# A change to a kernel

A Trainium2 kernel in raw Bass. Each change is traced through the code before it is run; then its result is given, and at the end why.

## The inputs

From the reference program:

~~~python
kernel_name = 'mk_seq_postln_d1_jaxref_r4_10acc4'
_drawn_inputs = setup_inputs
def setup_inputs(seed: int=0):
    np.random.seed(seed)
    _w = jnp.asarray
    def _L0_attn_setup():
        import jax, jax.numpy as jnp
        import numpy as np
        D_MODEL = 256
        D_STATE = 16
        D_CONV = 4
        EXPAND = 2
        D_INNER = EXPAND * D_MODEL
        DT_RANK = D_MODEL // 16
        BATCH = 4
        SEQ = 512
        key = jax.random.key(seed)
        ks = jax.random.split(key, 9)
        s = lambda k, shape, sc: jax.random.normal(k, shape, jnp.float32) * sc
        x = s(ks[0], (BATCH, SEQ, D_MODEL), 1.0)
        W_in = s(ks[1], (2 * D_INNER, D_MODEL), D_MODEL ** (-0.5))
        conv_w = s(ks[2], (D_INNER, D_CONV), D_CONV ** (-0.5))
        conv_b = s(ks[3], (D_INNER,), 0.02)
        W_xproj = s(ks[4], (DT_RANK + 2 * D_STATE, D_INNER), D_INNER ** (-0.5))
        W_dt = s(ks[5], (D_INNER, DT_RANK), DT_RANK ** (-0.5))
        b_dt = jax.random.uniform(ks[6], (D_INNER,), jnp.float32, -4.0, -1.0)
        A_log = jnp.log(jnp.tile(jnp.arange(1, D_STATE + 1, dtype=jnp.float32), (D_INNER, 1)))
        D_skip = jnp.ones((D_INNER,), jnp.float32)
        W_out = s(ks[7], (D_MODEL, D_INNER), D_INNER ** (-0.5))
        return dict(x=x, W_in=W_in, conv_w=conv_w, conv_b=conv_b, W_xproj=W_xproj, W_dt=W_dt, b_dt=b_dt, A_log=A_log, D_skip=D_skip, W_out=W_out)
    _L0_attn_in = _L0_attn_setup()
    def _L0_ffn_setup():
        import jax, jax.numpy as jnp
        import numpy as np
        DIM = 256
        HIDDEN = 768
        SCALE = 1.0 / 127.0
        def _dequant(w_int, dtype):
            return w_int.astype(dtype) * jnp.asarray(SCALE, dtype)
        key = jax.random.key(seed)
        k_x, k_g, k_u, k_d = jax.random.split(key, 4)
        x = jax.random.normal(k_x, (4, 512, DIM), dtype=jnp.float32)
        w_gate = jax.random.randint(k_g, (HIDDEN, DIM), -127, 128, dtype=jnp.int32)
        w_up = jax.random.randint(k_u, (HIDDEN, DIM), -127, 128, dtype=jnp.int32)
        w_down = jax.random.randint(k_d, (DIM, HIDDEN), -127, 128, dtype=jnp.int32)
        return {'x': x, 'w_gate': w_gate, 'w_up': w_up, 'w_down': w_down}
    _L0_ffn_in = _L0_ffn_setup()
    _d = {'L0_attn_x': _L0_attn_in['x'], 'L0_attn_W_in': _L0_attn_in['W_in'], 'L0_attn_conv_w': _L0_attn_in['conv_w'], 'L0_attn_conv_b': _L0_attn_in['conv_b'], 'L0_attn_W_xproj': _L0_attn_in['W_xproj'], 'L0_attn_W_dt': _L0_attn_in['W_dt'], 'L0_attn_b_dt': _L0_attn_in['b_dt'], 'L0_attn_A_log': _L0_attn_in['A_log'], 'L0_attn_D_skip': _L0_attn_in['D_skip'], 'L0_attn_W_out': _L0_attn_in['W_out'], 'L0_ffn_w_gate': _L0_ffn_in['w_gate'], 'L0_ffn_w_up': _L0_ffn_in['w_up'], 'L0_ffn_w_down': _L0_ffn_in['w_down']}
    _x0 = _d['L0_attn_x']
    _d['L0_attn_x'] = jax.random.normal(jax.random.fold_in(jax.random.key(seed), 1), (8, 1024, 256), dtype=_x0.dtype)
    del _x0
    return _d
def setup_inputs(seed=0):
    import zlib
    import numpy as np
    out = dict(_drawn_inputs(seed))
    spreads = {'L0_attn_D_skip': (1.0, 0.2)}
    factors = {'L0_attn_conv_b': 4.852}
    for name, (base, spread) in spreads.items():
        noise = np.random.default_rng([zlib.crc32(name.encode()), seed]).standard_normal(out[name].shape)
        drawn = base * np.exp(spread * noise) if base else spread * noise
        out[name] = jnp.asarray(drawn.astype(out[name].dtype))
    for name, factor in factors.items():
        out[name] = (out[name] * factor).astype(out[name].dtype)
    return out
~~~

## The kernel

This version passes the check below.

~~~python
from contextlib import ExitStack
import concourse.bass as bass
from concourse import mybir
P = 128
T = 512
TB = T // P
TS = 32
DECAYS = 2
DM = 256
DI = 512
CB = DI // P
N = 16
R = 16
KW = 4
HD = 768
HB = HD // P
DH = DM // P
EPS = 1e-5
QUADS = CB * N // 4
STEPS = CB * N
EXP_LN_SET = "natural_log_exp_and_others"
ALU = mybir.AluOpType
ACT = mybir.ActivationFunctionType
F32 = mybir.dt.float32
I32 = mybir.dt.int32
PE_SIDE = {
    (0, 1): [("xi", 0)], (0, 3): [("xi", 1)], (1, 1): [("xi", 2)], (1, 3): [("xi", 3), ("turn", 3)],
    (2, 1): [("z", 0)], (2, 2): [("z", 1), ("out", 0)], (3, 1): [("z", 2)], (4, 1): [("z", 3)],
    (4, 3): [("out", 1), ("out", 2)], (5, 0): [("out", 3), ("xproj", 0)], (5, 3): [("x1T", 0)],
    (6, 0): [("dt", 0), ("dt", 1)], (6, 1): [("x1T", 1), ("dt", 2), ("dt", 3)], (6, 3): [("turn", 0)],
    (7, 1): [("gate", 0)], (7, 2): [("up", 0)], (8, 1): [("gate", 1)], (8, 3): [("up", 1)],
    (9, 1): [("gate", 2)], (9, 3): [("up", 2)], (10, 0): [("turn", 1)], (10, 1): [("up", 3)],
    (10, 2): [("gate", 3)], (11, 2): [("gate", 4)], (11, 3): [("up", 4)], (12, 1): [("gate", 5)],
    (12, 2): [("up", 5)], (13, 2): [("down", 0)], (13, 3): [("turn", 2), ("down", 1)],
    (14, 3): [("down", 2)], (15, 1): [("down", 3)],
}
ACT_SIDE = {
    (0, 1): [("xi", 0)], (0, 3): [("xi", 1)], (1, 0): [("y", 3)], (1, 1): [("xi", 2)],
    (2, 0): [("xi", 3)], (2, 1): [("z", 0)], (2, 2): [("z", 1)], (4, 0): [("z", 2)], (4, 1): [("z", 3)],
    (5, 0): [("y", 0)], (5, 2): [("xproj", 0)], (6, 0): [("x1T", 0)], (6, 1): [("x1T", 1)],
    (7, 2): [("tanh", 0)], (8, 2): [("tanh", 1)], (9, 0): [("y", 1)], (9, 3): [("tanh", 2)],
    (10, 2): [("tanh", 3)], (11, 2): [("tanh", 4)], (12, 2): [("tanh", 5)],
    (13, 0): [("y", 2), ("log", 0)], (14, 2): [("log", 1)],
}
SILU_QUAD = 4
SILU_ORDER = [
    ("side", 0), ("decay", 0), ("hT", 0), ("decay", 1), ("hT", 1), ("decay", 2), ("side", 1),
    ("decay", 3), ("side", 2), ("side", 3), ("u", 0), ("u", 1), ("hT", 2), ("u", 2), ("u", 3), ("hT", 3),
    ("sz", 0), ("hT", 4), ("sz", 1), ("sz", 2), ("sz", 3), ("decay", 4), ("side", 4), ("hT", 5),
    ("decay", 5), ("side", 5), ("hT", 6), ("side", 6), ("decay", 6), ("hT", 7), ("side", 7), ("decay", 7),
]
DVE_SIDE = {
    (0, 0): [("dt_half", 1)], (0, 2): [("conv", 0, 0)], (0, 3): [("conv", 0, 1)],
    (1, 0): [("conv", 1, 0)], (1, 2): [("conv", 1, 1)],
    (1, 3): [("conv", 2, 0), ("norm2", 0), ("conv", 2, 1)], (2, 0): [("skip", 3), ("conv", 3, 0)],
    (2, 1): [("conv", 3, 1)], (2, 3): [("r1", 0)], (4, 3): [("r1", 1), ("r1", 2)], (5, 0): [("r1", 3)],
    (5, 1): [("norm1", 0)], (6, 1): [("xb", 0), ("xb", 1)], (6, 3): [("xb", 2)], (7, 0): [("xb", 3)],
    (7, 1): [("skip", 0), ("min", 0)], (7, 3): [("gs", 0)], (8, 1): [("hid", 0)], (8, 3): [("gs", 1)],
    (9, 1): [("hid", 1)], (9, 3): [("gs", 2), ("hid", 2)], (10, 1): [("skip", 1)], (10, 3): [("gs", 3)],
    (11, 3): [("gs", 4)], (12, 0): [("hid", 3), ("hid", 4)], (12, 2): [("gs", 5)], (13, 0): [("hid", 5)],
    (13, 2): [("dt_half", 0)], (13, 3): [("r2", 0), ("min", 1)], (14, 0): [("skip", 2)],
    (14, 2): [("r2", 1)], (15, 3): [("r2", 2), ("r2", 3)],
}
RING = 3
DENSE = [
    ("xi", 0), ("xi", 1), ("xi", 2), ("xi", 3), ("turn", 3), ("z", 0), ("z", 1), ("out", 0), ("z", 2),
    ("z", 3), ("out", 1), ("out", 2), ("out", 3), ("xproj", 0), ("x1T", 0), ("dt", 0), ("dt", 1),
    ("x1T", 1), ("dt", 2), ("dt", 3), ("turn", 0), ("gate", 0), ("up", 0), ("gate", 1), ("up", 1),
    ("gate", 2), ("up", 2), ("turn", 1), ("up", 3), ("gate", 3), ("gate", 4), ("up", 4), ("gate", 5),
    ("up", 5), ("down", 0), ("turn", 2), ("down", 1), ("down", 2), ("down", 3),
]
HEAD = ("xi", "xproj", "dt")
TAIL = ("out", "x1T", "gate", "up", "down")
POOL_GATE = {2: 3, 8: 0, 11: 1, 15: 2}
POOL_NORM = {0: 1, 6: 0}
class Chunk:
    def __init__(self, row, half):
        self.row, self.half = row, half
    def __add__(self, d):
        return Chunk(self.row, self.half + d)
    @property
    def parity(self):
        return self.half % 2
    def count(self, per, i):
        return self.row * (2 * per) + (self.half * per + i)
    def tokens(self):
        return self.row * (2 * T) + self.half * T
def wait(eng, sem, value):
    if not isinstance(value, int) or value > 0:
        eng.wait_ge(sem, value)
def decay_slot(parity, i):
    return (i + parity * (STEPS % DECAYS)) % DECAYS
def decay_before(parity, i):
    return i - DECAYS
def ring_slot(what, i):
    return DENSE.index((what, i)) % RING
def in_chunk(item, kind):
    what, i = item
    if what in TAIL or item == ("turn", CB - 1):
        return kind != "first"
    return kind != "end" and (what not in HEAD or kind != "last")
def one_round_back(what, i, kind, kind_of_previous):
    at, chunks = DENSE.index((what, i)) - RING, 0
    while True:
        if at < 0:
            at, chunks, kind = at + len(DENSE), chunks - 1, kind_of_previous
        if chunks < -1 or kind is None:
            return None
        if in_chunk(DENSE[at], kind):
            return DENSE[at], chunks
        at -= RING
def mamba_ffn(nc, x, xT, W_inT, conv_w, conv_b, W_xT, W_dtT, b_dt, A_log, D_skip, W_outT,
              w_gT, w_uT, w_dT, out):
    ROWS = x.shape[0] // (2 * T)
    bc_dram = nc.dram_tensor("bc_scratch", [2 * N, T], F32, kind="Internal").ap()
    with ExitStack() as ctx:
        def sb(name, shape, dt=F32):
            return ctx.enter_context(nc.sbuf_tensor(name, shape, dt))
        def pb(name):
            return ctx.enter_context(nc.psum_tensor(name, [P, 512], F32))
        def sem(name):
            return ctx.enter_context(nc.semaphore(name))
        w_in = sb("w_in", [P, DH, 2 * DI])
        w_x = sb("w_x", [P, CB, R + 2 * N])
        w_dt = sb("w_dt", [R, DI])
        w_out = sb("w_out", [P, CB, DM])
        w_g = sb("w_g", [P, DH, HD])
        w_u = sb("w_u", [P, DH, HD])
        w_d = sb("w_d", [P, HB, DM])
        cw = sb("cw", [P, CB, KW])
        cbias = sb("cbias", [P, CB])
        bdt = sb("bdt", [P, CB])
        dsk = sb("dsk", [P, CB])
        a_neg = sb("a_neg", [P, CB, N])
        ident = sb("ident", [P, P])
        of_token = sb("of_token", [P, TS])
        half_neg = sb("half_neg", [P, TB])
        eps = sb("eps", [P, TB])
        spare = sb("spare", [P, 1])
        xt = sb("xt", [P, 2, DH, T])
        res = sb("res", [P, TB, DM])
        xi = sb("xi", [P, 2, KW - 1 + T])
        hist = sb("hist", [P, CB, KW - 1])
        acc = sb("acc", [P, CB, T])
        u = sb("u", [P, 2, CB, T])
        dt = sb("dt", [P, CB, T])
        dtu = sb("dtu", [P, CB, T])
        sz = sb("sz", [P, CB, T])
        b_all = sb("b_all", [P, N, T])
        c_col = sb("c_col", [P, 4, N])
        diag_c = sb("diag_c", [P, 4, N, TS])
        dbl = sb("dbl", [R + 2 * N, T])
        drive = sb("drive", [P, 4, 2, T])
        h = sb("h", [P, 2, T, 4])
        state = sb("state", [P, STEPS])
        hT = sb("hT", [P, 2, T])
        yt = sb("yt", [P, T])
        yg = sb("yg", [P, CB, T])
        hid = sb("hid", [P, HB, T])
        stats = sb("stats", [P, 2, TB, 6])
        mv = sb("mv", [P, 2, TB, 2])
        var = sb("var", [P, 2, TB])
        rstd = sb("rstd", [P, 2, TB])
        tp = [pb(f"tp{i}") for i in range(2)]
        yb = pb("yb")
        ring = [pb(f"ring{i}") for i in range(RING)]
        decay = [pb(f"decay{i}") for i in range(DECAYS)]
        def bank(what, i):
            return ring[ring_slot(what, i)]
        l_in = sem("l_in"); l_cv = sem("l_cv"); l_w = sem("l_w"); l_xt = [sem("l_xt0"), sem("l_xt1")]; l_res = sem("l_res")
        st_bc = sem("st_bc"); l_c = sem("l_c"); l_b = [sem(f"l_b{g}") for g in range(4)]
        st_out = sem("st_out")
        p_t = sem("p_t"); p_y = sem("p_y"); p_xi = sem("p_xi"); p_z = sem("p_z"); p_x = sem("p_x")
        p_dt = sem("p_dt"); p_turn = sem("p_turn"); p_out = sem("p_out"); p_x1T = sem("p_x1T")
        p_gate = sem("p_gate"); p_up = sem("p_up"); p_down = sem("p_down")
        a_da = sem("a_da"); a_ev = sem("a_ev"); a_xi = sem("a_xi"); a_u = sem("a_u"); a_z = sem("a_z")
        a_sz = sem("a_sz"); a_dbl = sem("a_dbl"); a_e = sem("a_e"); a_ln = sem("a_ln")
        a_y = sem("a_y"); a_x1T = sem("a_x1T"); a_th = sem("a_th"); a_set = sem("a_set")
        v_h = sem("v_h"); v_st = sem("v_st"); v_y = sem("v_y"); v_conv = sem("v_conv")
        v_xb = sem("v_xb"); v_mn = sem("v_mn"); v_dt = sem("v_dt"); v_dtu = sem("v_dtu")
        v_r1 = sem("v_r1"); v_s1 = sem("v_s1"); v_x1 = sem("v_x1"); v_gs = sem("v_gs")
        v_hid = sem("v_hid"); v_r2 = sem("v_r2"); v_s2 = sem("v_s2"); v_o = sem("v_o")
        v_set = sem("v_set")
        g_set = sem("g_set"); g_dr = sem("g_dr"); g_dc = sem("g_dc"); g_y = sem("g_y")
        g_n = [sem("g_n1"), sem("g_n2")]
        conv_loads = [
            (cw[:, :, :], conv_w.rearrange("(a p) n -> p a n", p=P)),
            (cbias[:, :], conv_b),
        ]
        loads = [
            (w_x[:, :, :], W_xT.rearrange("(a p) n -> p a n", p=P)),
            (w_dt[:, :], W_dtT),
            (bdt[:, :], b_dt),
            (a_neg[:, :, :], A_log.rearrange("(a p) n -> p a n", p=P)),
            (dsk[:, :], D_skip),
            (w_out[:, :, :], W_outT.rearrange("(a p) n -> p a n", p=P)),
            (w_g[:, :, :].bitcast(I32), w_gT.rearrange("(a p) n -> p a n", p=P)),
            (w_u[:, :, :].bitcast(I32), w_uT.rearrange("(a p) n -> p a n", p=P)),
            (w_d[:, :, :].bitcast(I32), w_dT.rearrange("(a p) n -> p a n", p=P)),
        ]
        ALL_LOADED = 16 * (1 + len(loads))
        SETUP_V = 4
        block = ctx.enter_context(nc.Block())
        @block.sync
        def _(eng):
            def load_xt(k):
                eng.dma_start(xt[:, k.parity, :, :],
                              xT[:, bass.ds(k.tokens(), T)].rearrange("(a p) t -> p a t", p=P))\
                   .then_inc(l_xt[k.parity], 16)
            def spread_bc(k, b_first=False):
                wait(eng, a_dbl, k.count(2, 2))
                eng.dma_start(bc_dram, dbl[R:R + 2 * N, :]).then_inc(st_bc, 16)
                wait(eng, st_bc, k.count(16, 16))
                if b_first:
                    for g in range(4):
                        load_b(g)
                for n in range(N):
                    g, s = n // 4, n % 4
                    eng.dma_start(c_col[s:P - 3 + s:4, g, :], bc_dram[N + n, :].rearrange("(b t) -> t b", t=TS),
                                  allow_slow_non_contiguous=True).then_inc(l_c, 16)
            def load_b(g):
                src = bc_dram[4 * g:4 * g + 4, :].rearrange("(o n) t -> o n t", o=1)
                eng.dma_start(b_all[:, 4 * g:4 * g + 4, :], src.to_broadcast([P, 4, T]))\
                   .then_inc(l_b[g], 16)
            def store(k):
                wait(eng, v_o, k.count(4, 4))
                eng.dma_start(out[bass.ds(k.tokens(), T), :].rearrange("(a p) d -> p a d", p=P),
                              res[:, :, :]).then_inc(st_out, 16)
            def load_res(k):
                wait(eng, st_out, k.count(16, 0))
                eng.dma_start(res[:, :, :],
                              x[bass.ds(k.tokens(), T), :].rearrange("(a p) d -> p a d", p=P))\
                   .then_inc(l_res, 16)
            def chunk(k, tail, head, more, late=True):
                if late:
                    store(k + -2)
                if tail:
                    load_res(k + -1)
                if head:
                    spread_bc(k + 1)
                if more:
                    if tail:
                        wait(eng, p_up, k.count(6, 0))
                    else:
                        wait(eng, p_z, k.count(4, 4))
                    load_xt(k + 2)
                if head:
                    for g in range(4):
                        wait(eng, g_dr, k.count(32, 24 + 2 * g + 2))
                        load_b(g)
            load_xt(Chunk(0, 0))
            for half in (slice(0, DI), slice(DI, 2 * DI)):
                eng.dma_start(w_in[:, :, half], W_inT[:, half].rearrange("(a p) n -> p a n", p=P))\
                   .then_inc(l_in if half.start == 0 else l_w, 16)
                if half.start == 0:
                    for dst, src in conv_loads:
                        eng.dma_start(dst, src).then_inc(l_cv, 16)
            for dst, src in loads:
                eng.dma_start(dst, src).then_inc(l_w, 16)
            load_xt(Chunk(0, 1))
            spread_bc(Chunk(0, 0), b_first=True)
            for half in range(2):
                chunk(Chunk(0, half), half == 1, True, True, False)
            with eng.Fori(1, ROWS - 1) as row:
                for half in range(2):
                    chunk(Chunk(row, half), True, True, True)
            for half in range(2):
                chunk(Chunk(ROWS - 1, half), True, half == 0, False)
            kl = Chunk(ROWS - 1, 1)
            store(kl + -1)
            load_res(kl)
            store(kl)
            eng.wait_ge(st_out, 2 * ROWS * 16)
        @block.gpsimd
        def _(eng):
            def drive_unit(k, j):
                cb, n = j // 8, 2 * (j % 8)
                wait(eng, v_h, k.count(STEPS, 2 * (j - 4) + 2))
                if cb == 0 and n % 4 == 0:
                    wait(eng, l_b[n // 4], k.count(16, 16))
                if j % 16 == 0:
                    wait(eng, v_dtu, k.count(2, j // 16 + 1))
                src = dtu[:, cb, :].rearrange("p (o t) -> p o t", o=1).to_broadcast([P, 2, T])
                nc.gpsimd.tensor_tensor(drive[:, j % 4, :, :], src, b_all[:, n:n + 2, :],
                                        ALU.mult).then_inc(g_dr, 1)
            def diagonals(k, g):
                if g == 0:
                    wait(eng, l_c, k.count(16 * N, 16 * N))
                wait(eng, p_y, k.count(64, -64 + 4 * (12 + g) + 4))
                mask = of_token[:, :].rearrange("p (o t) -> p o t", o=1).to_broadcast([P, N, TS])
                col = c_col[:, g, :].rearrange("p (b o) -> p b o", o=1).to_broadcast([P, N, TS])
                nc.gpsimd.tensor_tensor(diag_c[:, g, :, :], mask, col, ALU.mult).then_inc(g_dc, 1)
            def gate_y(k, cb):
                wait(eng, v_y, k.count(4, cb + 1))
                wait(eng, a_sz, k.count(4, cb + 1))
                nc.gpsimd.tensor_tensor(yg[:, cb, :], yg[:, cb, :], sz[:, cb, :], ALU.mult).then_inc(g_y, 1)
            def inverse_std(k, norm):
                wait(eng, (v_s1, v_s2)[norm], k.count(8, 8))
                nc.gpsimd.tensor_tensor(var[:, norm, :], mv[:, norm, :, 1], eps[:, :], ALU.add)\
                  .then_inc(g_n[norm], 1)
                eng.wait_ge(g_n[norm], k.count(2, 1))
                nc.gpsimd.tensor_tensor(rstd[:, norm, :], var[:, norm, :], half_neg[:, :], ALU.pow)\
                  .then_inc(g_n[norm], 1)
            def chunk(k, tail, head, late=True, first=False):
                for q in range(QUADS):
                    drive_unit(k, 2 * q)
                    drive_unit(k, 2 * q + 1)
                    if q == 1 and first:
                        for g in range(3):
                            diagonals(k, g)
                    if q in POOL_GATE:
                        cb = POOL_GATE[q]
                        if cb < CB - 1:
                            gate_y(k, cb)
                        elif not first:
                            gate_y(k + -1, cb)
                    if POOL_NORM.get(q) == 1 and late:
                        inverse_std(k + -2, 1)
                    if POOL_NORM.get(q) == 0 and tail:
                        inverse_std(k + -1, 0)
                    if q in ((2,) if first else (0, 1)):
                        diagonals(k, 3 if first else q + 2)
                    if q in (14, 15) and head:
                        diagonals(k + 1, q - 14)
            nc.gpsimd.memset(ident[:, :], 0.0).then_inc(g_set, 1)
            nc.gpsimd.memset(half_neg[:, :], -0.5).then_inc(g_set, 1)
            nc.gpsimd.memset(eps[:, :], EPS).then_inc(g_set, 1)
            nc.gpsimd.memset(of_token[:, :], 1.0).then_inc(g_set, 1)
            eng.wait_ge(g_set, 4)
            nc.gpsimd.affine_select(out=ident[:, :], in_=ident[:, :], compare_op=ALU.not_equal, fill=1.0,
                                    base=0, pattern=[[-1, P]], channel_multiplier=1).then_inc(g_set, 1)
            eng.wait_ge(g_set, 5)
            for base, sign in ((0, 1), (3, -1)):
                nc.gpsimd.affine_select(out=of_token[:, :], in_=of_token[:, :], compare_op=ALU.is_ge,
                                        fill=0.0, base=base, pattern=[[-4 * sign, TS]],
                                        channel_multiplier=sign).then_inc(g_set, 1)
                eng.wait_ge(g_set, 6 if sign > 0 else 7)
            for half in range(2):
                chunk(Chunk(0, half), half == 1, True, False, half == 0)
            with eng.Fori(1, ROWS - 1) as row:
                for half in range(2):
                    chunk(Chunk(row, half), True, True)
            for half in range(2):
                chunk(Chunk(ROWS - 1, half), True, half == 0)
            inverse_std(Chunk(ROWS - 1, 0), 1)
            gate_y(Chunk(ROWS - 1, 1), CB - 1)
            inverse_std(Chunk(ROWS - 1, 1), 0)
            inverse_std(Chunk(ROWS - 1, 1), 1)
        @block.scalar
        def _(eng):
            act = nc.scalar.activation
            def decay_step(k, i):
                cb, n = i // N, i % N
                wait(eng, v_h, k.count(STEPS, decay_before(k.parity, i) + 1))
                if i % 32 == 0:
                    wait(eng, v_dt, k.count(2, i // 32 + 1))
                act(decay[decay_slot(k.parity, i)][:, :], dt[:, cb, :], ACT.Exp,
                    scale=a_neg[:, cb, n:n + 1]).then_inc(a_da, 1)
            def evacuate(k, g):
                wait(eng, p_t, k.count(64, g + 1))
                wait(eng, p_y, k.count(64, g - 1))
                act(hT[:, g % 2, :], tp[g % 2][:, :], ACT.Copy).then_inc(a_ev, 1)
            def copy_xi(k, cb):
                wait(eng, p_xi, k.count(4, cb + 1))
                if cb >= 2:
                    wait(eng, v_conv, k.count(20, 5 * (cb - 1)))
                else:
                    wait(eng, v_dtu, k.count(2, 0))
                wait(eng, a_u, k.count(4, 0))
                act(acc[:, cb, :], bank("xi", cb)[:, :], ACT.Identity, scale=cw[:, cb, KW - 1:KW],
                    bias=cbias[:, cb:cb + 1]).then_inc(a_xi, 1)
                act(xi[:, cb % 2, KW - 1:], bank("xi", cb)[:, :], ACT.Copy).then_inc(a_xi, 1)
            def copy_z(k, cb):
                wait(eng, p_z, k.count(4, cb + 1))
                wait(eng, g_y, k.count(4, cb - 3))
                act(sz[:, cb, :], bank("z", cb)[:, :], ACT.Copy).then_inc(a_z, 1)
            def copy_y(k, cb):
                wait(eng, p_y, k.count(64, 16 * (cb + 1)))
                wait(eng, p_turn, k.count(4, cb))
                act(yt[:, :], yb[:, :], ACT.Copy).then_inc(a_y, 1)
            def silu_u(k, cb):
                wait(eng, v_conv, k.count(20, 5 * (cb + 1)))
                wait(eng, v_y, k.count(4, -4))
                act(u[:, k.parity, cb, :], acc[:, cb, :], ACT.Silu).then_inc(a_u, 1)
            def silu_z(k, cb):
                eng.wait_ge(a_z, k.count(4, cb + 1))
                act(sz[:, cb, :], sz[:, cb, :], ACT.Silu).then_inc(a_sz, 1)
            def copy_dbl(k):
                wait(eng, p_x, k.count(1, 1))
                wait(eng, st_bc, k.count(16, 0))
                for b in range(2):
                    act(dbl[:, b * T // 2:(b + 1) * T // 2], bank("xproj", 0)[b * P // 2:b * P // 2 + R + 2 * N, 0:T // 2],
                        ACT.Copy).then_inc(a_dbl, 1)
            def softplus_log(k, half):
                tmp = xi[:, :, 0:T]
                wait(eng, v_mn, k.count(2, half + 1))
                act(tmp, tmp, ACT.Exp).then_inc(a_e, 1)
                eng.wait_ge(a_e, k.count(2, half + 1))
                act(tmp, tmp, ACT.Ln, bias=1.0).then_inc(a_ln, 1)
            def copy_x1T(k, dh):
                wait(eng, p_x1T, k.count(2, dh + 1))
                act(xt[:, (k.parity + 1) % 2, dh, :], bank("x1T", dh)[:, :], ACT.Copy).then_inc(a_x1T, 1)
            def tanh_gate(k, m):
                wait(eng, p_gate, k.count(6, m + 1))
                act(hid[:, m, :], bank("gate", m)[:, :], ACT.Tanh, scale=0.5).then_inc(a_th, 1)
            def side(k, q, j, tail, head, first):
                for what, i in ACT_SIDE.get((q, j), []):
                    if what == "xi" and head:
                        copy_xi(k + 1, i)
                    if what == "z":
                        copy_z(k, i)
                    if what == "xproj" and head:
                        copy_dbl(k + 1)
                    if what == "log" and head:
                        if i == 0:
                            nc.scalar.preload_act_table_set(EXP_LN_SET)
                        softplus_log(k + 1, i)
                    if what == "y":
                        if i < CB - 1:
                            copy_y(k, i)
                        elif not first:
                            copy_y(k + -1, i)
                    if what == "x1T" and tail:
                        copy_x1T(k + -1, i)
                    if what == "tanh" and tail:
                        tanh_gate(k + -1, i)
            def decays(k, q, j, head):
                i = 4 * q + 2 + j
                if i < STEPS:
                    decay_step(k, i)
                elif head:
                    decay_step(k + 1, i - STEPS)
            def evacuations(k, q, j, first):
                if q >= 1:
                    evacuate(k, 4 * (q - 1) + j)
                elif not first:
                    evacuate(k + -1, 60 + j)
            def silu_quads(k, q, tail, head):
                for step in SILU_ORDER:
                    what, i = step
                    if what == "decay":
                        decays(k, q + i // 4, i % 4, head)
                    if what == "hT":
                        evacuations(k, q + i // 4, i % 4, False)
                    if what == "side":
                        side(k, q + i // 4, i % 4, tail, head, False)
                    if what == "u" and head:
                        silu_u(k + 1, i)
                    if what == "sz":
                        silu_z(k, i)
            def chunk(k, tail, head, first=False):
                q = 0
                while q < QUADS:
                    if q == SILU_QUAD:
                        silu_quads(k, q, tail, head)
                        q += 2
                        continue
                    for j in range(4):
                        decays(k, q, j, head)
                        evacuations(k, q, j, first)
                        side(k, q, j, tail, head, first)
                    q += 1
            k0 = Chunk(0, 0)
            eng.wait_ge(l_cv, 16 * len(conv_loads))
            for cb in range(CB):
                copy_xi(k0, cb)
            for cb in range(CB):
                silu_u(k0, cb)
            copy_dbl(k0)
            nc.scalar.preload_act_table_set(EXP_LN_SET)
            eng.wait_ge(l_w, ALL_LOADED)
            act(a_neg[:, :, :], a_neg[:, :, :], ACT.Exp).then_inc(a_set, 1)
            softplus_log(k0, 0)
            eng.wait_ge(v_set, SETUP_V)
            decay_step(k0, 0)
            decay_step(k0, 1)
            softplus_log(k0, 1)
            for half in range(2):
                chunk(Chunk(0, half), half == 1, True, half == 0)
            with eng.Fori(1, ROWS - 1) as row:
                for half in range(2):
                    chunk(Chunk(row, half), True, True)
            for half in range(2):
                chunk(Chunk(ROWS - 1, half), True, half == 0)
            kl = Chunk(ROWS - 1, 1)
            for g in range(60, 64):
                evacuate(kl, g)
            copy_y(kl, CB - 1)
            for dh in range(DH):
                copy_x1T(kl, dh)
            for m in range(HB):
                tanh_gate(kl, m)
        @block.vector
        def _(eng):
            tt, ts, stt = nc.vector.tensor_tensor, nc.vector.tensor_scalar, nc.vector.scalar_tensor_tensor
            def scan(k, i):
                q = i // 4
                wait(eng, a_da, k.count(STEPS, i + 1))
                if i % 2 == 0:
                    wait(eng, g_dr, k.count(32, i // 2 + 1))
                if i % 4 == 0:
                    wait(eng, p_t, k.count(64, 4 * (q - 1)))
                start = 0.0
                if k.parity:
                    start = state[:, i:i + 1]
                    if i == 0:
                        eng.wait_ge(v_st, k.count(QUADS // 2, QUADS // 2))
                elif i % 4 == 0 and q >= 2:
                    eng.wait_ge(v_st, k.count(QUADS // 2, q - 1))
                nc.vector.tensor_tensor_scan(h[:, q % 2, :, i % 4], decay[decay_slot(k.parity, i)][:, :],
                                             drive[:, (i // 2) % 4, i % 2, :], start, ALU.mult, ALU.add)\
                  .then_inc(v_h, 1)
            def save_state(k, q):
                eng.wait_ge(v_h, k.count(STEPS, 4 * q + 4))
                nc.vector.tensor_copy(state[:, 4 * q:4 * q + 4], h[:, q % 2, T - 1, :]).then_inc(v_st, 1)
            def add_skip(k, cb):
                wait(eng, p_turn, k.count(4, cb + 1))
                if cb == 0:
                    wait(eng, p_out, k.count(4, 0))
                    wait(eng, a_u, k.count(4, 4))
                stt(yg[:, cb, :], u[:, k.parity, cb, :], dsk[:, cb:cb + 1], bank("turn", cb)[:, :], ALU.mult, ALU.add)\
                    .then_inc(v_y, 1)
            def conv(k, cb, part):
                s = cb % 2
                done = 5 * cb
                if part == 0:
                    wait(eng, v_conv, k.count(20, done))
                    wait(eng, v_dtu, k.count(2, 0))
                    if k.parity:
                        nc.vector.tensor_copy(xi[:, s, 0:KW - 1], hist[:, cb, :]).then_inc(v_conv, 1)
                    else:
                        nc.vector.memset(xi[:, s, 0:KW - 1], 0.0).then_inc(v_conv, 1)
                    wait(eng, a_xi, k.count(8, 2 * cb + 2))
                    eng.wait_ge(v_conv, k.count(20, done + 1))
                    nc.vector.tensor_copy(hist[:, cb, :], xi[:, s, T:T + KW - 1])\
                      .then_inc(v_conv, 1)
                for tap in ((2,), (1, 0))[part]:
                    eng.wait_ge(v_conv, k.count(20, done + 4 - tap))
                    stt(acc[:, cb, :], xi[:, s, tap:tap + T], cw[:, cb, tap:tap + 1], acc[:, cb, :],
                        ALU.mult, ALU.add).then_inc(v_conv, 1)
            def add_bias(k, cb):
                wait(eng, p_dt, k.count(4, cb + 1))
                if cb == 0:
                    wait(eng, a_u, k.count(4, 4))
                ts(acc[:, cb, :], bank("dt", cb)[:, :], bdt[:, cb:cb + 1], None, ALU.add).then_inc(v_xb, 1)
            def clamp(k, half):
                eng.wait_ge(v_xb, k.count(4, 2 * half + 2))
                if half == 1:
                    eng.wait_ge(v_dt, k.count(2, 1))
                else:
                    eng.wait_ge(v_conv, k.count(20, 20))
                ts(xi[:, :, 0:T], acc[:, 2 * half:2 * half + 2, :], 40.0, None, ALU.min).then_inc(v_mn, 1)
            def dt_half(k, half):
                two = slice(2 * half, 2 * half + 2)
                wait(eng, a_ln, k.count(2, half + 1))
                wait(eng, a_da, k.count(STEPS, -STEPS + 32 * (half + 1)))
                tt(dt[:, two, :], acc[:, two, :], xi[:, :, 0:T], ALU.max).then_inc(v_dt, 1)
                eng.wait_ge(v_dt, k.count(2, half + 1))
                wait(eng, a_u, k.count(4, 4))
                wait(eng, g_dr, k.count(32, -32 + 16 * (half + 1)))
                tt(dtu[:, two, :], dt[:, two, :], u[:, k.parity, two, :], ALU.mult).then_inc(v_dtu, 1)
            def add_and_stats(k, tb, norm, ready, what, done, stat):
                wait(eng, ready, k.count(4, tb + 1))
                if norm == 0 and tb == 0:
                    wait(eng, l_res, k.count(16, 16))
                tt(res[:, tb, :], bank(what, tb)[:, 0:DM], res[:, tb, :], ALU.add).then_inc(done, 1)
                eng.wait_ge(done, k.count(4, tb + 1))
                nc.vector.bn_stats(stats[:, norm, tb, :], res[:, tb, :]).then_inc(stat, 1)
                eng.wait_ge(stat, k.count(8, 2 * tb + 1))
                nc.vector.memset(spare[:, :], 0.0)
                nc.vector.bn_aggr(mv[:, norm, tb, :], stats[:, norm, tb, :]).then_inc(stat, 1)
            def normalise(k, norm, done):
                wait(eng, g_n[norm], k.count(2, 2))
                for tb in range(TB):
                    ts(res[:, tb, :], res[:, tb, :], mv[:, norm, tb, 0:1], rstd[:, norm, tb:tb + 1],
                       ALU.subtract, ALU.mult).then_inc(done, 1)
            def gate_silu(k, m):
                wait(eng, a_th, k.count(6, m + 1))
                stt(hid[:, m, :], hid[:, m, :], 1.0, bank("gate", m)[:, :], ALU.add, ALU.mult).then_inc(v_gs, 1)
            def hidden(k, m):
                wait(eng, p_up, k.count(6, m + 1))
                eng.wait_ge(v_gs, k.count(6, m + 1))
                tt(hid[:, m, :], bank("up", m)[:, :], hid[:, m, :], ALU.mult).then_inc(v_hid, 1)
            def side(k, q, j, tail, head, first, late):
                for what, i, *part in DVE_SIDE.get((q, j), []):
                    if what == "dt_half":
                        if i == 1:
                            dt_half(k, 1)
                        elif head:
                            dt_half(k + 1, 0)
                    if what == "conv" and head:
                        conv(k + 1, i, part[0])
                    if what == "skip":
                        if i < CB - 1:
                            add_skip(k, i)
                        elif not first:
                            add_skip(k + -1, i)
                    if what == "xb" and head:
                        add_bias(k + 1, i)
                    if what == "min" and head:
                        clamp(k + 1, i)
                    if what == "r1" and tail:
                        add_and_stats(k + -1, i, 0, p_out, "out", v_r1, v_s1)
                    if what == "norm1" and tail:
                        normalise(k + -1, 0, v_x1)
                    if what == "gs" and tail:
                        gate_silu(k + -1, i)
                    if what == "hid" and tail:
                        hidden(k + -1, i)
                    if what == "r2" and tail:
                        add_and_stats(k + -1, i, 1, p_down, "down", v_r2, v_s2)
                    if what == "norm2" and late:
                        normalise(k + -2, 1, v_o)
            def chunk(k, tail, head, first=False, late=True):
                for q in range(QUADS):
                    for j in range(4):
                        scan(k, 4 * q + j)
                        side(k, q, j, tail, head, first, late)
                    if not k.parity:
                        save_state(k, q)
            k0 = Chunk(0, 0)
            eng.wait_ge(l_cv, 16 * len(conv_loads))
            for cb in range(CB):
                conv(k0, cb, 0)
                conv(k0, cb, 1)
            eng.wait_ge(l_w, ALL_LOADED)
            for w, s in ((w_g, 1.0 / 127.0), (w_u, 1.0 / 127.0)):
                ts(w[:, :, :], w[:, :, :].bitcast(I32), s, None, ALU.mult).then_inc(v_set, 1)
            ts(w_d[:, :, :], w_d[:, :, :].bitcast(I32), 1.0 / 127.0, 0.5, ALU.mult, ALU.mult)\
                .then_inc(v_set, 1)
            eng.wait_ge(a_set, 1)
            ts(a_neg[:, :, :], a_neg[:, :, :], -1.0, None, ALU.mult).then_inc(v_set, 1)
            for cb in range(CB):
                add_bias(k0, cb)
            clamp(k0, 0)
            dt_half(k0, 0)
            clamp(k0, 1)
            for half in range(2):
                chunk(Chunk(0, half), half == 1, True, half == 0, False)
            with eng.Fori(1, ROWS - 1) as row:
                for half in range(2):
                    chunk(Chunk(row, half), True, True)
            for half in range(2):
                chunk(Chunk(ROWS - 1, half), True, half == 0)
            kl = Chunk(ROWS - 1, 1)
            normalise(kl + -1, 1, v_o)
            add_skip(kl, CB - 1)
            for tb in range(TB):
                add_and_stats(kl, tb, 0, p_out, "out", v_r1, v_s1)
            normalise(kl, 0, v_x1)
            for m in range(HB):
                gate_silu(kl, m)
                hidden(kl, m)
            for tb in range(TB):
                add_and_stats(kl, tb, 1, p_down, "down", v_r2, v_s2)
            normalise(kl, 1, v_o)
        @block.tensor
        def _(eng):
            mm = nc.tensor.matmul
            def transposes(k, g):
                q, f = g // 4, g % 4
                if f == 0:
                    wait(eng, v_h, k.count(STEPS, 4 * q + 4))
                wait(eng, a_ev, k.count(64, g - 1))
                for b in range(4):
                    t0 = (4 * f + b) * TS
                    last = nc.tensor.transpose(tp[g % 2][:, b * P:(b + 1) * P],
                                               h[:, q % 2, t0:t0 + TS, :].rearrange("p t s -> p (t s)"), ident[:, :])
                last.then_inc(p_t, 1)
            def sum_states(k, g):
                q, f = g // 4, g % 4
                if g % 16 == 0:
                    wait(eng, a_y, k.count(4, g // 16))
                if g < 16 and f == 0:
                    wait(eng, g_dc, k.count(4, q + 1))
                wait(eng, a_ev, k.count(64, g + 1))
                for b in range(4):
                    last = mm(yb[b * TS:(b + 1) * TS, f * P:(f + 1) * P], diag_c[:, q % 4, 4 * f + b, :],
                              hT[:, g % 2, b * P:(b + 1) * P], start=g % 16 == 0, stop=q % 4 == 3,
                              skip_group_check=True)
                last.then_inc(p_y, 1)
            def product(bank, pairs, done):
                for i, (lhsT, rhs) in enumerate(pairs):
                    last = mm(bank, lhsT, rhs, start=i == 0, stop=i == len(pairs) - 1)
                last.then_inc(done, 1)
            def room(k, what, i, kind, kind_of_previous):
                found = one_round_back(what, i, kind, kind_of_previous)
                if found is None:
                    return
                (w, n), chunks = found
                k = k + chunks
                evacuated = {
                    "xi": (a_xi, (k + 1).count(8, 2 * n + 2)),
                    "z": (a_z, k.count(4, n + 1)),
                    "xproj": (a_dbl, (k + 1).count(2, 2)),
                    "dt": (v_xb, (k + 1).count(4, n + 1)),
                    "turn": (v_y, (k if n < CB - 1 else k + -1).count(4, n + 1)),
                    "out": (v_r1, (k + -1).count(4, n + 1)),
                    "x1T": (a_x1T, (k + -1).count(2, n + 1)),
                    "gate": (v_gs, (k + -1).count(6, n + 1)),
                    "up": (v_hid, (k + -1).count(6, n + 1)),
                    "down": (v_r2, (k + -1).count(4, n + 1)),
                }
                wait(eng, *evacuated[w])
            def in_xi(k, cb):
                if cb == 0:
                    wait(eng, l_xt[k.parity], k.row * 16 + (k.half // 2 + 1) * 16)
                product(bank("xi", cb)[:, :], [(w_in[:, d, cb * P:(cb + 1) * P], xt[:, k.parity, d, :])
                                               for d in range(DH)], p_xi)
            def in_z(k, cb):
                product(bank("z", cb)[:, :], [(w_in[:, d, DI + cb * P:DI + (cb + 1) * P], xt[:, k.parity, d, :])
                                              for d in range(DH)], p_z)
            def x_proj(k):
                wait(eng, a_u, k.count(4, 4))
                for c in range(CB):
                    for b in range(2):
                        last = mm(bank("xproj", 0)[b * P // 2:b * P // 2 + R + 2 * N, 0:T // 2], w_x[:, c, :],
                                  u[:, k.parity, c, b * T // 2:(b + 1) * T // 2],
                                  start=c == 0, stop=c == CB - 1)
                last.then_inc(p_x, 1)
            def dt_proj(k, cb):
                if cb == 0:
                    wait(eng, a_dbl, k.count(2, 2))
                product(bank("dt", cb)[:, :], [(w_dt[:, cb * P:(cb + 1) * P], dbl[0:R, :])], p_dt)
            def turn_y(k, cb):
                wait(eng, a_y, k.count(4, cb + 1))
                for tb in range(TB):
                    last = nc.tensor.transpose(bank("turn", cb)[:, tb * P:(tb + 1) * P],
                                               yt[:, tb * P:(tb + 1) * P], ident[:, :])
                last.then_inc(p_turn, 1)
            def out_proj(k, tb):
                if tb == 0:
                    wait(eng, g_y, k.count(4, 4))
                product(bank("out", tb)[:, 0:DM], [(yg[:, c, tb * P:(tb + 1) * P], w_out[:, c, :])
                                                   for c in range(CB)], p_out)
            def turn_x1(k, dh):
                wait(eng, v_x1, k.count(4, 4))
                for tb in range(TB):
                    last = nc.tensor.transpose(bank("x1T", dh)[:, tb * P:(tb + 1) * P],
                                               res[:, tb, dh * P:(dh + 1) * P], ident[:, :])
                last.then_inc(p_x1T, 1)
            def gate_up(k, m, weight, to, done):
                if m == 0:
                    wait(eng, a_x1T, k.count(2, 2))
                x1 = xt[:, (k.parity + 1) % 2, :, :]
                product(to[:, :], [(weight[:, d, m * P:(m + 1) * P], x1[:, d, :])
                                   for d in range(DH)], done)
            def down(k, tb):
                if tb == 0:
                    wait(eng, v_hid, k.count(6, 6))
                product(bank("down", tb)[:, 0:DM], [(hid[:, m, tb * P:(tb + 1) * P], w_d[:, m, :])
                                                    for m in range(HB)], p_down)
            def dense(k, what, i):
                if what == "xi":
                    in_xi(k + 1, i)
                if what == "z":
                    in_z(k, i)
                if what == "xproj":
                    x_proj(k + 1)
                if what == "dt":
                    dt_proj(k + 1, i)
                if what == "turn":
                    turn_y(k if i < CB - 1 else k + -1, i)
                if what == "out":
                    out_proj(k + -1, i)
                if what == "x1T":
                    turn_x1(k + -1, i)
                if what == "gate":
                    gate_up(k + -1, i, w_g, bank("gate", i), p_gate)
                if what == "up":
                    gate_up(k + -1, i, w_u, bank("up", i), p_up)
                if what == "down":
                    down(k + -1, i)
            def side(k, q, j, kind, kind_of_previous):
                for what, i in PE_SIDE.get((q, j), []):
                    if in_chunk((what, i), kind):
                        room(k, what, i, kind, kind_of_previous)
                        dense(k, what, i)
            def chunk(k, kind, kind_of_previous):
                first = kind == "first"
                for q in range(QUADS):
                    for j in range(4):
                        g = 4 * (q - 1) + j
                        if g >= 0:
                            transposes(k, g)
                        elif not first:
                            transposes(k + -1, 64 + g)
                        side(k, q, j, kind, kind_of_previous)
                        if g >= 1:
                            sum_states(k, g - 1)
                        elif not first:
                            sum_states(k + -1, 63 + g)
            eng.wait_ge(l_in, 16)
            k0 = Chunk(0, 0)
            for cb in range(CB):
                wait(eng, a_xi, 2 * (cb - RING + 1))
                in_xi(k0, cb)
            eng.wait_ge(l_w, ALL_LOADED)
            wait(eng, a_xi, 2 * CB)
            x_proj(k0)
            for cb in range(CB):
                wait(eng, v_xb, cb)
                dt_proj(k0, cb)
            wait(eng, v_xb, CB)
            eng.wait_ge(g_set, 5)
            eng.wait_ge(v_set, SETUP_V)
            chunk(Chunk(0, 0), "first", None)
            chunk(Chunk(0, 1), "steady", "first")
            with eng.Fori(1, ROWS - 1) as row:
                for half in range(2):
                    chunk(Chunk(row, half), "steady", "steady")
            chunk(Chunk(ROWS - 1, 0), "steady", "steady")
            kl = Chunk(ROWS - 1, 1)
            chunk(kl, "last", "steady")
            for g in range(60, 64):
                transposes(kl, g)
                sum_states(kl, g - 1)
            sum_states(kl, 63)
            for what, i in DENSE:
                if in_chunk((what, i), "end"):
                    room(kl + 1, what, i, "end", "last")
                    dense(kl + 1, what, i)
def kernel(L0_attn_x, L0_attn_W_in, L0_attn_conv_w, L0_attn_conv_b, L0_attn_W_xproj, L0_attn_W_dt,
           L0_attn_b_dt, L0_attn_A_log, L0_attn_D_skip, L0_attn_W_out, L0_ffn_w_gate, L0_ffn_w_up,
           L0_ffn_w_down):
    import numpy as np
    import concourse.bacc as bacc
    from concourse.bass_utils import run_bass_kernel_spmd
    def columns(v):
        return np.asarray(v).reshape(-1, P).T
    x = np.ascontiguousarray(L0_attn_x).reshape(-1, DM)
    arrays = {
        "x": x, "xT": x.T, "W_inT": L0_attn_W_in.T, "conv_w": L0_attn_conv_w, "conv_b": columns(L0_attn_conv_b),
        "W_xT": L0_attn_W_xproj.T, "W_dtT": L0_attn_W_dt.T, "b_dt": columns(L0_attn_b_dt), "A_log": L0_attn_A_log,
        "D_skip": columns(L0_attn_D_skip), "W_outT": L0_attn_W_out.T, "w_gT": L0_ffn_w_gate.T,
        "w_uT": L0_ffn_w_up.T, "w_dT": L0_ffn_w_down.T,
    }
    arrays = {f"in_{k}": np.ascontiguousarray(v) for k, v in arrays.items()}
    nc = bacc.Bacc("TRN2", target_bir_lowering=False, num_devices=1)
    args = [nc.dram_tensor(k, v.shape, mybir.dt.from_np(v.dtype), kind="ExternalInput").ap()
            for k, v in arrays.items()]
    out = nc.dram_tensor("out", x.shape, F32, kind="ExternalOutput").ap()
    mamba_ffn(nc, *args, out)
    got = run_bass_kernel_spmd(nc, [arrays], core_ids=[0]).results[0]["out"]
    return got.reshape(L0_attn_x.shape)
~~~

## The check

Each version is built for the chip and then run in the instruction-level simulator with its race detector on. The run must end, and the outputs must be finite and agree with the reference within bounds. A version can fail by a data race, a semaphore race, a deadlock, NaN or inf, wrong values, a read of memory that it has not written, or a refusal by the build. The simulator fills memory that was never written with NaN and refuses most reads of bytes that still belong to an earlier tile.

## Change 1, to the kernel above

~~~diff
--- before.py
+++ after.py
@@ -5,7 +5,7 @@
 T = 512
 TB = T // P
 TS = 32
-DECAYS = 2
+DECAYS = 3
 DM = 256
 DI = 512
 CB = DI // P
@@ -57,17 +57,17 @@
     (5, 1): [("norm1", 0)], (6, 1): [("xb", 0), ("xb", 1)], (6, 3): [("xb", 2)], (7, 0): [("xb", 3)],
     (7, 1): [("skip", 0), ("min", 0)], (7, 3): [("gs", 0)], (8, 1): [("hid", 0)], (8, 3): [("gs", 1)],
     (9, 1): [("hid", 1)], (9, 3): [("gs", 2), ("hid", 2)], (10, 1): [("skip", 1)], (10, 3): [("gs", 3)],
-    (11, 3): [("gs", 4)], (12, 0): [("hid", 3), ("hid", 4)], (12, 2): [("gs", 5)], (13, 0): [("hid", 5)],
+    (11, 0): [("hid", 3)], (11, 3): [("gs", 4)], (12, 0): [("hid", 4)], (12, 2): [("gs", 5)], (13, 0): [("hid", 5)],
     (13, 2): [("dt_half", 0)], (13, 3): [("r2", 0), ("min", 1)], (14, 0): [("skip", 2)],
     (14, 2): [("r2", 1)], (15, 3): [("r2", 2), ("r2", 3)],
 }
-RING = 3
+RING = 2
 DENSE = [
     ("xi", 0), ("xi", 1), ("xi", 2), ("xi", 3), ("turn", 3), ("z", 0), ("z", 1), ("out", 0), ("z", 2),
     ("z", 3), ("out", 1), ("out", 2), ("out", 3), ("xproj", 0), ("x1T", 0), ("dt", 0), ("dt", 1),
     ("x1T", 1), ("dt", 2), ("dt", 3), ("turn", 0), ("gate", 0), ("up", 0), ("gate", 1), ("up", 1),
     ("gate", 2), ("up", 2), ("turn", 1), ("up", 3), ("gate", 3), ("gate", 4), ("up", 4), ("gate", 5),
-    ("up", 5), ("down", 0), ("turn", 2), ("down", 1), ("down", 2), ("down", 3),
+    ("up", 5), ("down", 0), ("turn", 2), ("down", 1), ("down", 2), ("down", 3), ("pass", 0),
 ]
 HEAD = ("xi", "xproj", "dt")
 TAIL = ("out", "x1T", "gate", "up", "down")
@@ -91,11 +91,16 @@
 def decay_slot(parity, i):
     return (i + parity * (STEPS % DECAYS)) % DECAYS
 def decay_before(parity, i):
-    return i - DECAYS
+    if i >= DECAYS:
+        return i - DECAYS
+    slot = decay_slot(parity, i)
+    return max(j for j in range(STEPS) if decay_slot(1 - parity, j) == slot) - STEPS
 def ring_slot(what, i):
     return DENSE.index((what, i)) % RING
 def in_chunk(item, kind):
     what, i = item
+    if what == "pass":
+        return False
     if what in TAIL or item == ("turn", CB - 1):
         return kind != "first"
     return kind != "end" and (what not in HEAD or kind != "last")
~~~

### Trace

1. The diff, hunk by hunk.
 - `DECAYS = 3`: three `decay` PSUM banks instead of two.
 - `DVE_SIDE`: `("hid", 3)` moves from (12, 0) to a new entry (11, 0); `("hid", 4)` stays at (12, 0).
 - `RING = 2`: two `ring` banks. It also enters `ring_slot`, `one_round_back` and the prologue wait `2 * (cb - RING + 1)`.
 - `DENSE` gains `("pass", 0)` as entry 39, so its length is 40.
 - `decay_before` treats i < DECAYS through the other parity's slots.
 - `in_chunk` returns False for "pass".

2. PSUM space: tp 2 + yb 1 + ring 2 + decay 3 = 8 banks of 2 KiB. The Trainium skill's PSUM page gives 8 per partition, so it fits exactly. SBUF is unchanged.

3. Does the decay rotation stay consistent across chunks? 64 % 3 = 1, so parity 0 uses i % 3 and parity 1 uses (i + 1) % 3.
 - Parity 1, i = 0, 1, 2 takes slots 1, 2, 0. Last users in parity 0 are 61, 62, 63, so `decay_before` gives -3, -2, -1.
 - Parity 0, i = 0, 1, 2 takes slots 0, 1, 2. Last users in parity 1 are 62, 63, 61, giving -2, -1, -3.
 - The wait `k.count(STEPS, before + 1)` for parity 0, i = 0 is 64c - 1, which is exactly scan 62 of the preceding chunk. For i = 1 it is 64c, scan 63.
 - A middle step i = 30 waits for 28, scan 27, with 30 % 3 = 27 % 3. In chunk 0 the first three values are -1, 0, -2 and are skipped, over fresh banks.
 `scan` reads the same `decay_slot` after `a_da` i + 1. Each overwrite follows its reader.

4. Can those waits hang ScalarE? Decay (k+1, 1) is issued at (15, 3) and needs scan 63, whose decay was issued at (15, 1). Elsewhere the wait is one scan looser than before. No cycle. `dt_half` guards `dt` by its own `a_da` wait, so the looser lead exposes nothing there.

5. Ring slots. Length 40 is even, so stepping back by 2 across the wrap keeps the slot: xi0 (0) finds 38, down3; xi1 (1) meets 39, pass, rejected, then 37, down2. "pass" is never returned, so `evacuated[w]` has no missing key, and `dense` never runs for it.

6. Prologue: xi cb = 2 waits `a_xi` 2 (xi0 copied, slot 0), cb = 3 waits 4 (xi1, slot 1). x_proj uses slot 1 after `a_xi` 8. dt0 shares slot 1, after `a_dbl` 2; each later dt waits `v_xb` cb; the chunk begins after `v_xb` 4. Closed.

7. The real question is deadlock: does a tighter ring make TensorE wait for work that stands behind TensorE? Bounds from the code:
 - VectorE quad q+1 starts with `p_t` 4q, met by TensorE's transposes at (q, 3), before that side. So a TensorE side at (q, 0..2) may wait on VectorE sides through quad q only.
 - `evacuate` at (q, j) needs `p_y` g - 1, the sum after TensorE side (q, j-1). So, as far as `evacuate` goes, TensorE side (q, j) may wait on ScalarE sides through (q, j).
 - A scan needs a decay issued two positions earlier, giving VectorE three positions of lead, within the quad bound.

8. Steady items with their new predecessors, first half:
 - xi2 (1,1): xi0, ACT (0,1). xi3: xi1, ACT (0,3). turn3 (1,3): xi2, ACT (1,1), whose `v_conv` 5 comes from (0,3).
 - z0 (2,1): xi3, ACT (2,0). z1 (2,2): turn3, skip at (2,0). out0: z0, ACT (2,1). z2 (3,1): z1. z3 (4,1): out0, DVE (2,3).
 - out1 (4,3): z2, ACT (4,0). out2: z3, ("side", 1), which follows decay (4,2), i = 20, needing scan 17; DVE gets there.
 - out3 (5,0): out1, r1 at (4,3). xproj: out2, same place. x1T0 (5,3): out3, (5,0).
 - dt0 (6,0): xproj, ACT (5,2). dt1 (6,0): x1T0, ACT (6,0): its decay 26 needs scan 23, its evacuation needs the transposes already done at (6,0) and the sum from (5,3). Tight, closed.
 - x1T1 (6,1): dt0, xb at (6,1), after `p_dt` 1. dt2: dt1, xb 1 also (6,1), its product already issued at (6,0). dt3: x1T1, ACT (6,1), exactly at the bound and allowed.

9. Second half:
 - turn0 (6,3): dt2, (6,3). gate0 (7,1): dt3, (7,0). up0 (7,2): turn0, (7,1). gate1 (8,1): gs0 (7,3). up1 (8,3): hid0 (8,1). gate2 (9,1): gs1. up2 (9,3): hid1 (9,1).
 - turn1 (10,0): gs2 (9,3). up3 (10,1): hid2 (9,3). gate3 (10,2): turn1, skip at (10,1).
 - gate4 (11,2): up3, hid3. At its old place (12,0) this would pass the bound; now (11,0) is in quad 11. Its inputs are up3 from (10,1) and `v_gs` 4 from (10,3), fed by tanh3 at ACT (10,2). Closed, and `hid` order stays 0 to 5.
 - up4: gs3 (10,3). gate5 (12,1): gs4 (11,3). up5 (12,2): hid4 (12,0). down0 (13,2): gs5 (12,2). turn2 (13,3): hid5 (13,0).
 - down1 (13,3): down0, r2 0 at (13,3), preceded by dt_half at (13,2), whose `a_ln` comes from ACT (13,0). down2 (14,3): skip 2 (14,0), fed by turn2. down3 (15,1): r2 1 (14,2).
 - Next xi0 waits r2 3 at (15,3), fed by down3 at (15,1).

10. Partial chunks. In "first", z1 skips turn3 to xi2, z3 finds z0, xproj finds z3, dt1 finds z2, dt3 finds dt0, turn1 finds dt3. The second chunk's xi0 reaches turn0 and its xi1 turn2, both true last users. In "last", turn3 finds the old down3 and z0 the old down2; gate0 finds x1T1. In "end", turn3 finds down3 and out0 down2.

11. The tail on VectorE runs gs m, hid m alternately. up3 needs hid2 (gate2, up2 issued); gate3 needs gs2; gate4 needs hid3, with gate3 and up3 issued; up5 needs hid4, with gate4 and up4 issued. No cycle.

12. Do shared buffers lose an ordering that the ring gave? `hid` rewrites follow `p_gate`, behind the preceding down on TensorE, and the skill states that matmuls complete in program order. `dbl` keeps `p_x`, `yt` keeps `p_turn`, `yg` keeps `p_out`. Independent of the ring depth.

13. Weighed: no race, hang or wrong slot was found. The riskiest new access is gate4 overwriting up3's bank at (11,2), closed by hid3 at (11,0) and `wait(eng, *evacuated[w])`; next is dt3 over x1T1 at (6,1). The forecast is a pass.

Verdict before the run: it passes the check (chance of passing: 93 in 100).

### Result

The version passed the check. It also gave the right result on a Trainium2 chip.

## Why change 1 passed

A near version failed with a data race:

~~~text
PsumBankConflict: PSUM bank conflict (core 0): Activation WRITE(decay0) and the earlier DVE READ(decay0) both use PSUM bank 5, partitions 0-31, and nothing orders them: the earlier instruction is DVE instruction #282 and engine Activation is only synchronized with DVE instructions through #281.
[cut]
~~~

From that version to this one:

~~~diff
--- before.py
+++ after.py
@@ -68,5 +68,5 @@
     ("x1T", 1), ("dt", 2), ("dt", 3), ("turn", 0), ("gate", 0), ("up", 0), ("gate", 1), ("up", 1),
     ("gate", 2), ("up", 2), ("turn", 1), ("up", 3), ("gate", 3), ("gate", 4), ("up", 4), ("gate", 5),
-    ("up", 5), ("down", 0), ("turn", 2), ("down", 1), ("down", 2), ("down", 3),
+    ("up", 5), ("down", 0), ("turn", 2), ("down", 1), ("down", 2), ("down", 3), ("pass", 0),
 ]
 HEAD = ("xi", "xproj", "dt")
@@ -92,9 +92,14 @@
     return (i + parity * (STEPS % DECAYS)) % DECAYS
 def decay_before(parity, i):
-    return i - DECAYS
+    if i >= DECAYS:
+        return i - DECAYS
+    slot = decay_slot(parity, i)
+    return max(j for j in range(STEPS) if decay_slot(1 - parity, j) == slot) - STEPS
 def ring_slot(what, i):
     return DENSE.index((what, i)) % RING
 def in_chunk(item, kind):
     what, i = item
+    if what == "pass":
+        return False
     if what in TAIL or item == ("turn", CB - 1):
         return kind != "first"
~~~

The easiest break is the step into an even chunk. `decay_slot` shifts by 64 % 3 = 1 for parity 1 only. At a parity 0 entry the last users are therefore not three steps back: slot 0 was last used by step 62 and slot 1 by step 63, so `decay_before` must give -2 and -1. The line `max(j for j in range(STEPS) if decay_slot(1 - parity, j) == slot) - STEPS` gives exactly that.

The near version returned `i - DECAYS`, which is -3 and -2 there, so each wait was one scan short. Its message matches: an Activation write of `decay0` against DVE read #282, synchronized only through #281. The pair is likely decay step 0 of a parity 0 chunk against scan 62. At parity 1 both formulas agree.

The rule comes from the skill page: two engines must not access one bank and quadrant at once. The code supplies the order only through the `v_h` count.

`("pass", 0)` guards the ring in the same way. With 39 entries and `RING` 2, `("xi", 0)` would look back to `("down", 2)` in slot 1, while slot 0 was last used by `("down", 3)`. The printed message does not show that fault; no run shows it alone. With 40 entries the slot survives the wrap.

The trace in hindsight. Step 3 decided it, recounting the parity 0 entry as -2, -1, -3; step 5 did the same for the ring wrap. One step is false.

Step 4, "Elsewhere the wait is one scan looser than before": at parity 0, i = 0 the old and new values are both -2, and at i = 2 the value goes from 0 to -3, three scans looser. The finding of no hang is untouched.

The bound in step 7 and the move of `("hid", 3)` recount correctly. The pass settles for this build the doubts about hangs at gate4 in (11, 2) and at dt1 and dt3 in quad 6. The chip gave the right result too.

To carry over. When a buffer rotation gets a depth that does not divide the steps per loop body, recompute the last user of each slot at every chunk boundary and parity, and compare it with the semaphore count waited for. Do the same for any list walked modulo that depth.
